# A change to a kernel

A Trainium2 kernel in raw Bass. Each change is traced through the code before it is run; then its result is given, and at the end why.

## The inputs

From the reference program:

~~~python
kernel_name = 'mk_hybrid_d4_jaxref_r8_8521d3'
~~~

The reference program's inputs, by name, type and shape:

~~~text
L0_attn_a_X: float32 [8, 512, 128]
L0_attn_a_Wq: float32 [128, 128]
L0_attn_a_Wv: float32 [128, 128]
L0_attn_a_q_norm_w: float32 [16, 8]
L0_attn_a_v_norm_w: float32 [16, 8]
L0_attn_b_Wq: float32 [128, 128]
L0_attn_b_Wk: float32 [128, 128]
L0_attn_b_Wv: float32 [128, 128]
L0_ffn_gate_w: float32 [8, 128]
L0_ffn_expert_bias: float32 [8]
L0_ffn_w_up: float32 [8, 512, 128]
L0_ffn_w_down: float32 [8, 128, 512]
L1_attn_a_Wqkv: float32 [128, 384]
L1_attn_a_bqkv: float32 [384]
L1_attn_a_Wout: float32 [128, 128]
L1_attn_a_bout: float32 [128]
L1_attn_b_Wk: float32 [128, 128]
L1_attn_b_Wq: float32 [128, 128]
L1_attn_b_Wv: float32 [128, 128]
L1_ffn_Wg: float32 [128, 8]
L1_ffn_bg: float32 [8]
L1_ffn_W1: float32 [8, 128, 512]
L1_ffn_b1: float32 [8, 512]
L1_ffn_W2: float32 [8, 512, 128]
L1_ffn_b2: float32 [8, 128]
L2_attn_a_Wq: float32 [128, 128]
L2_attn_a_bq: float32 [128]
L2_attn_a_Wk: float32 [128, 128]
L2_attn_a_bk: float32 [128]
L2_attn_a_Wv: float32 [128, 128]
L2_attn_a_bv: float32 [128]
L2_attn_a_Wo: float32 [128, 128]
L2_attn_a_bo: float32 [128]
L2_attn_b_w_qkv: float32 [128, 384]
L2_attn_b_w_proj: float32 [128, 128]
L2_attn_b_b_proj: float32 [128]
L2_attn_b_ln_gamma: float32 [128]
L2_attn_b_ln_beta: float32 [128]
L2_ffn_w_gate: float32 [352, 128]
L2_ffn_w_up: float32 [352, 128]
L2_ffn_w_down: float32 [128, 352]
L3_attn_a_qkv_w: float32 [384, 128]
L3_attn_a_qkv_b: float32 [384]
L3_attn_a_proj_w: float32 [128, 128]
L3_attn_a_proj_b: float32 [128]
L3_attn_b_w_norm_in: float32 [128]
L3_attn_b_w_norm_out: float32 [128]
L3_attn_b_router_w1: float32 [128, 64]
L3_attn_b_router_w2: float32 [64, 3]
L3_attn_b_router_b2: float32 [3]
L3_attn_b_ttt_w1: float32 [128, 32]
L3_attn_b_ttt_b1: float32 [32]
L3_attn_b_ttt_w2: float32 [32, 32]
L3_attn_b_ttt_b2: float32 [32]
L3_attn_b_lambdas: float32 [8]
L3_attn_b_slr_wq1: float32 [128, 32]
L3_attn_b_slr_wq2: float32 [128, 32]
L3_attn_b_slr_wk1: float32 [128, 32]
L3_attn_b_slr_wk2: float32 [128, 32]
L3_attn_b_slr_wv: float32 [128, 32]
L3_attn_b_slr_wo: float32 [32, 128]
L3_attn_b_slr_lam: float32 []
L3_attn_b_landmarks: float32 [64, 128]
L3_attn_b_mix_w: float32 [256, 128]
L3_attn_b_bus_compress: float32 [128, 128]
L3_attn_b_bus_expand: float32 [128, 128]
L3_attn_b_bus_publish: float32 [128, 128]
L3_ffn_w_gate: float32 [352, 128]
L3_ffn_w_up: float32 [352, 128]
L3_ffn_w_down: float32 [128, 352]
~~~

## The kernel

This version passes the check below. Parts that the changes do not touch are left out, as marked.

~~~python
import math
from contextlib import ExitStack
import numpy as np
import concourse.bass as bass
from concourse import mybir
FP32 = mybir.dt.float32
BF16 = mybir.dt.bfloat16
I32 = mybir.dt.int32
U32 = mybir.dt.uint32
ALU = mybir.AluOpType
ACT = mybir.ActivationFunctionType
AX = mybir.AxisListType
B, S, D = 8, 512, 128
# ... lines 14 to 16 left out
H, HD = 16, 8
# ... lines 18 to 32 left out
class Signal:
    def __init__(self, sem):
        self.sem, self.base, self.per = sem, PRIME, 0
    def begin(self, per):
        self.per = per
# ... lines 38 to 41 left out
    def upto(self, n):
        return self.base + n
    def end(self, rounds):
        self.base += rounds * self.per
class Chain:
    def __init__(self, signal, eng, i, passed=None):
        self.s, self.eng, self.i, self.k, self.passed = signal, eng, i, 0, passed
    def link(self, ins):
        self.k += 1
        ins.then_inc(self.s.sem, 1)
        self.eng.wait_ge(self.s.sem, self.s.at(self.i, self.k))
        if self.passed is not None:
            self.eng.sem_inc(self.passed, 1)
    def close(self):
        assert self.k <= self.s.per, (self.k, self.s.per)
        if self.s.per > self.k:
            self.eng.sem_inc(self.s.sem, self.s.per - self.k)
class Core:
    def __init__(self, nc, ctx):
        self.nc, self.ctx = nc, ctx
# ... lines 62 to 65 left out
    def begin(self, **per):
        out = []
        for name, n in per.items():
            s = self.signals[name]
            s.begin(n)
            out.append(s)
        return out
# ... lines 73 to 75 left out
class Landed:
    def __init__(self, core, name):
        self.sem, self.count = core.ctx.enter_context(core.nc.semaphore(name)), 0
# ... lines 79 to 108 left out
def load_stage(core, dram):
    nc = core.nc
    core.pool_passed = core.ctx.enter_context(nc.semaphore("pool_passed"))
    core.w = {}
    core.X = core.sb("X", [P, NT, D])
    core.XN = core.sb("XN", [P, NT, D])
    core.XNT = core.sb("XNT", [P, NT * P])
    core.identf = core.sb("identf", [P, P])
    core.identb = core.sb("identb", [P, P], BF16)
    core.mask_qk = core.sb("mask_qk", [P, P], BF16)
    core.mask_kq = core.sb("mask_kq", [P, P], BF16)
    core.pair_q = core.sb("pair_q", [P, P], BF16)
    core.pair_k = core.sb("pair_k", [P, P], BF16)
    core.ones_rows = core.sb("ones_rows", [24, S], BF16)
    core.pick_rows = core.sb("pick_rows", [3 * 32, B, P], BF16)
    core.keep_kq = core.sb("keep_kq", [P, P])
    core.ones = core.sb("ones", [P, P])
    core.iota8 = core.sb("iota8", [P, 8])
    core.minus_half = core.sb("minus_half", [P, 8])
    core.grid_base = core.sb("grid_base", [P, 1])
    core.w_inT = core.sb("w_inT", [P, 2 * HID])
    core.w_outT = core.sb("w_outT", [P, 3, D])
    core.onesb = core.sb("onesb", [P, P], BF16)
    core.earlier = core.sb("earlier", [P, P], BF16)
    core.rank8 = core.sb("rank8", [P, 8])
    core.tri8 = core.sb("tri8", [P, 8, 8])
    core.iota_blocks = core.sb("iota_blocks", [P, ROUTED])
    core.zeros = core.sb("zeros", [P, D])
    core.rows_in = nc.dram_tensor("rows_in", [2 * ROUTED * P, D], FP32).ap()
    core.rows_out = nc.dram_tensor("rows_out", [2 * ROUTED * P, D], FP32).ap()
    core.cleared = Landed(core, "rows_cleared")
    core.clears = 4
    core.scattered = [Landed(core, f"scattered{h}") for h in range(2)]
    core.fetched = [Landed(core, f"fetched{k}") for k in range(3)]
    core.stored = [Landed(core, f"rows_stored{h}") for h in range(2)]
    core.gathered = [Landed(core, f"gathered{b}") for b in range(B)]
    core.room_up = core.sb("room_up", [P, 8, S])
    core.room_down = core.sb("room_down", [P, 8, TB, D])
    core.pieces_stored = [Landed(core, f"{n}_pieces_stored") for n in "qk"]
    core.stack_ready = [Landed(core, f"stack_ready{half}") for half in range(2)]
    core.max_placed = [Landed(core, f"max_placed{half}") for half in range(2)]
    core.ones_placed = Landed(core, "ones_placed")
    core.loads2 = core.ctx.enter_context(nc.semaphore("weights2_loaded"))
    core.work_base = None
    made = core.ctx.enter_context(nc.semaphore("constants_made"))
    done = core.ctx.enter_context(nc.semaphore("x_loaded"))
    core.loads = core.ctx.enter_context(nc.semaphore("weights_loaded"))
    core.dram, core.loads2_count = dram, 0
    dram_now = {name: src for name, src in dram.items() if name not in LATER}
    core.loads_pending = 16 * (len(dram_now) - 1)
# ... lines 159 to 161 left out
    with nc.Block() as block:
        @block.sync
        def _(sp):
            sp.dma_start(core.X[:, :, :], token_view(dram["X"])).then_inc(done, 16)
            for name, src in dram_now.items():
                if name != "X":
                    dst = core.w[name][tuple(slice(0, x) for x in src.shape)]
                    sp.dma_start(dst, src).then_inc(core.loads, 16)
            sp.wait_ge(done, 16)
        @block.vector
        def _(dve):
            for s in core.signals.values():
                dve.sem_inc(s.sem, PRIME)
        @block.gpsimd
        def _(pool):
# ... lines 177 to 212 left out
            pool.memset(core.grid_base[:, :], GRID_BASE).then_inc(made, 1)
# ... lines 214 to 228 left out
def store_stage(core, out):
    nc = core.nc
    stored = core.ctx.enter_context(nc.semaphore("stored"))
    with nc.Block() as block:
        @block.sync
        def _(sp):
            sp.dma_start(token_view(out), core.X[:, :, :]).then_inc(stored, 16)
            sp.wait_ge(stored, 16)
def norm_stage(core, name, turned=True):
    nc = core.nc
    with ExitStack() as ctx:
# ... lines 240 to 242 left out
        rstd = ctx.enter_context(nc.sbuf_tensor(f"{name}_rstd", [P, 2, TB], FP32))
        ps = ctx.enter_context(nc.psum_tensor(f"{name}_ps", [P, 4, S], FP32))
        sig = core.begin(dve_step=1, stats_ready=1, rstd_ready=1, norm_ready=1, pool_norm_ready=1, normT_in_psum=1,
                         normT_ready=1)
        dve_step, stats_ready, rstd_ready, norm_ready, pool_norm_ready, normT_in_psum, normT_ready = sig
        block = ctx.enter_context(nc.Block())
# ... lines 249 to 251 left out
            def _(sp):
                sp.wait_ge(core.loads, pending)
# ... lines 254 to 260 left out
        def _(dve):
            ch = Chain(dve_step, dve, 0)
            for b in range(B + 1):
                u = b % 2
                if b < B:
                    for t in range(TB):
                        st = dve.bn_stats(stats[:, u, t, :], core.X[:, b * TB + t, :])
                    ch.link(st)
                    if b >= 2:
                        dve.wait_ge(pool_norm_ready.sem, pool_norm_ready.upto(b - 1))
                    for t in range(TB):
                        ag = dve.bn_aggr(mv[:, u, t, :], stats[:, u, t, :])
                    ch.link(ag)
                    dve.tensor_scalar(var[:, u, :], mv[:, u, :, 1], LN_EPS, None, ALU.add).then_inc(stats_ready.sem, 1)
                if b > 0:
                    normalise(dve, b - 1, (0, 1)).then_inc(norm_ready.sem, 1)
            dve_step.per = ch.k
        @block.gpsimd
        def _(pool):
            for b in range(B):
                u = b % 2
                pool.wait_ge(stats_ready.sem, stats_ready.upto(b + 1))
                if b >= 2:
                    pool.wait_ge(norm_ready.sem, norm_ready.upto(b - 1))
                pool.tensor_tensor(rstd[:, u, :], var[:, u, :], core.minus_half[:, 0:TB], ALU.pow).then_inc(rstd_ready.sem, 1)
                normalise(pool, b, (2, 3)).then_inc(pool_norm_ready.sem, 1)
        if turned:
            @block.tensor
            def _(pe):
                for b in range(B):
                    if b >= 4:
                        pe.wait_ge(normT_ready.sem, normT_ready.upto(b - 3))
                    pe.wait_ge(norm_ready.sem, norm_ready.upto(b + 1))
                    for t in range(TB):
                        if t == 2:
                            pe.wait_ge(pool_norm_ready.sem, pool_norm_ready.upto(b + 1))
                        tr = pe.transpose(ps[:, b % 4, t * P:(t + 1) * P], core.XN[:, b * TB + t, :], core.identf[:, :])
                    tr.then_inc(normT_in_psum.sem, 1)
            @block.scalar
            def _(act):
                for b in range(B):
                    act.wait_ge(normT_in_psum.sem, normT_in_psum.upto(b + 1))
                    act.activation(core.XNT[:, b * S:(b + 1) * S], ps[:, b % 4, :], ACT.Copy).then_inc(normT_ready.sem, 1)
    for s in sig[1:5]:
        s.per = B
    for s in sig[5:]:
        s.per = B * turned
    core.end(1, sig)
class RowNorm:
    def __init__(self, core, sb, banks, passes=1):
        self.core, self.banks, self.passes = core, banks, passes
# ... lines 312 to 316 left out
        self.sig = core.begin(row_stats_ready=B, row_rstd_ready=B, row_bias_ready=B, row_norm_ready=B, rowT_in_psum=B, rowT_ready=B)
# ... lines 318 to 336 left out
    def normalise(self, act, b):
        act.wait_ge(self.bias_ready.sem, self.bias_ready.upto(b + 1))
        for n in range(b % B * TB, (b % B + 1) * TB):
            e = act.activation(self.core.XN[:, n, :], self.core.X[:, n, :], ACT.Identity, bias=self.shift[:, n:n + 1],
                               scale=self.rstd[:, n:n + 1])
        e.then_inc(self.norm_ready.sem, 1)
    def normalise_tile(self, act, b, t):
# ... lines 344 to 346 left out
        e = act.activation(self.core.XN[:, n, :], self.core.X[:, n, :], ACT.Identity, bias=self.shift[:, n:n + 1],
                           scale=self.rstd[:, n:n + 1])
# ... lines 349 to 371 left out
def heads_attention_stage(core, name, w, wo=None, bo=None, qk_bias=None, v_bias=None, rope=None, eps=0.0,
                          out_norm=None, grouped=False, carry=False):
    nc = core.nc
    scale = 1.0 if grouped else 1.0 / math.sqrt(HD)
# ... lines 376 to 384 left out
    ALL = B * STEPS
# ... lines 386 to 391 left out
    with ExitStack() as ctx:
# ... lines 393 to 433 left out
        sig = core.begin(spare_ready=1, spare_read=1, first_piece=1, q_pieces_ready=1, k_pieces_ready=1, scores_ready=1, scores_read=1,
# ... lines 435 to 442 left out
        if grouped:
            flat_stored = own.enter_context(nc.semaphore(f"{name}_flat_stored"))
            regrouped = [own.enter_context(nc.semaphore(f"{name}_{n}_regrouped")) for n in "qk"]
        block = ctx.enter_context(nc.Block())
# ... lines 447 to 516 left out
        def _(sp):
            def store_pieces(n, a):
                sp.wait_ge(pieces_ready[a].sem, pieces_ready[a].upto(n + 1))
                if n >= 1:
                    for half in range(2):
                        sp.wait_ge(stack_ready[half].sem, stack_ready[half].after(4 * n))
# ... lines 523 to 526 left out
            def place_stack(n, half):
                for a in range(2):
                    sp.wait_ge(pieces_stored[a].sem, pieces_stored[a].after(PLACES * (n + 1)))
                if n >= 2:
                    sp.wait_ge(scoresT_ready.sem, scoresT_ready.upto((n - 2) * STEPS + (2 * half + 2) * L))
                for a, dst in enumerate((qs[n % 2], ks[n % 2])):
                    for hh in range(2):
                        sp.dma_start(dst[64 * hh:64 * hh + STACK, 4 * half:4 * half + 4, :],
                                     stack[a, :, 2 * hh + half].rearrange("k d c s -> k d (c s)")).then_inc(stack_ready[half].sem, 16)
            def place_max(n):
                b, half = n // 2, n % 2
                sp.wait_ge(spare_read.sem, spare_read.upto(use["max", n] + 1))
                for hh in range(2):
                    sp.dma_start(qs[b % 2][64 * hh + M_ROW:64 * hh + M_ROW + 3, 4 * half:4 * half + 4, :],
                                 mT[12 * hh:12 * hh + 12, :]).then_inc(max_placed[half].sem, 16)
# ... lines 542 to 678 left out
        def _(act):
            def exponentials(T, b, g, l):
# ... lines 681 to 685 left out
                act.activation(probs(n % 3, c, 0)[:, 2 * p:2 * p + 2, :], ps_t[:, :, 0:width[c]],
                               ACT.Exp, scale=scale).then_inc(probs_ready.sem, 1)
# ... lines 688 to 817 left out
        def _(dve):
# ... lines 819 to 828 left out
            def split_maxima(n):
                b, half = n // 2, n % 2
                dve.wait_ge(scores_read.sem, scores_read.upto(b * STEPS + (2 * half + 2) * L))
# ... lines 832 to 851 left out
            def subtract_first(what, n):
# ... lines 853 to 856 left out
                dve.tensor_tensor(turn[a][1][:, :], ps_x[:, :], piece[a][0][:, :], ALU.subtract).then_inc(spare_read.sem, 1)
# ... lines 858 to 957 left out
    spare_ready.per = spare_read.per = len(use)
    scores_ready.per = scores_read.per = scoresT_ready.per = probs_ready.per = ALL
    probs_kept.per = ALL * causal
    max_ready.per = 2 * B
    q_pieces_ready.per = k_pieces_ready.per = B
    first_piece.per = 2 * B * (rope is None and not grouped)
    pv_ready.per, pv_read.per = B * QUADS * NC, B * QUADS
    bias_added.per = B * out_normed
    stats_ready.per = rstd_ready.per = B * out_normed
    out_ready.per = B * (out_normed or grouped)
    out_read.per = B
    v_ready.per = B * grouped
# ... lines 970 to 976 left out
def batch_norm_stage(core, name):
    nc = core.nc
    with ExitStack() as ctx:
# ... lines 980 to 992 left out
        sig = core.begin(dve_step=1, stats_ready=1, out_ready=1, sum_ready=1, rstd_ready=1, row_bias_ready=1, norm_ready=B)
        dve_step, stats_ready, out_ready, sum_ready, rstd_ready, shift_ready, norm_ready = sig
        made = ctx.enter_context(nc.semaphore(f"{name}_made"))
        block = ctx.enter_context(nc.Block())
# ... lines 997 to 999 left out
        def _(dve):
            ch = Chain(dve_step, dve, 0)
            dve.memset(average[:, :], 1.0 / P).then_inc(made, 1)
            for b in range(B):
                for t in range(TB):
                    e = dve.bn_stats(stats[:, b, t, :], core.XN[:, b * TB + t, :])
            ch.link(e)
            for b in range(B):
                e = dve.bn_aggr(mv[:, b, :], stats[:, b, :, :].rearrange("p t s -> p (t s)"))
            ch.link(e)
            dve.tensor_copy(both[:, 0, :], mv[:, :, 0])
            ch.link(dve.tensor_tensor(sq[:, :], mv[:, :, 0], mv[:, :, 0], ALU.mult))
            dve.tensor_tensor(both[:, 1, :], sq[:, :], mv[:, :, 1], ALU.add).then_inc(stats_ready.sem, 1)
            dve.wait_ge(out_ready.sem, out_ready.upto(1))
            ch.link(dve.tensor_copy(mean[:, :, :], ps[:, :, :]))
            ch.link(dve.tensor_tensor(msq[:, :], mean[:, 0, :], mean[:, 0, :], ALU.mult))
            ch.link(dve.tensor_tensor(var[:, :], mean[:, 1, :], msq[:, :], ALU.subtract))
            dve.tensor_scalar(var[:, :], var[:, :], LN_EPS, None, ALU.add).then_inc(sum_ready.sem, 1)
            dve.wait_ge(rstd_ready.sem, rstd_ready.upto(1))
            dve.scalar_tensor_tensor(shift[:, :], mean[:, 0, :], -1.0, rstd[:, :], ALU.mult, ALU.mult).then_inc(shift_ready.sem, 1)
            for b in range(B):
                dve.wait_ge(norm_ready.sem, norm_ready.upto(b + 1))
                e = dve.tensor_tensor(batch(core.X, b), batch(core.X, b), batch(core.XN, b), ALU.add)
            ch.link(e)
            dve_step.per = ch.k
        @block.gpsimd
        def _(pool):
            pool.wait_ge(sum_ready.sem, sum_ready.upto(1))
            pool.tensor_tensor(rstd[:, :], var[:, :], core.minus_half[:, 0:1].broadcast_to([P, B]), ALU.pow).then_inc(rstd_ready.sem, 1)
        @block.tensor
        def _(pe):
            pe.wait_ge(made, 1)
            pe.wait_ge(stats_ready.sem, stats_ready.upto(1))
            pe.matmul(ps[:, :, :].rearrange("p a b -> p (a b)"), average[:, :], both[:, :, :].rearrange("p a b -> p (a b)"),
                      start=True, stop=True).then_inc(out_ready.sem, 1)
        @block.scalar
        def _(act):
            act.wait_ge(shift_ready.sem, shift_ready.upto(1))
            for b in range(B):
                act.activation(batch(core.XN, b), batch(core.XN, b), ACT.Identity, bias=shift[:, b:b + 1],
                               scale=rstd[:, b:b + 1]).then_inc(norm_ready.sem, 1)
    core.end(1, sig)
def single_head_attention_stage(core, name, w):
    nc = core.nc
    scale = 1.0 / math.sqrt(D)
    with ExitStack() as ctx:
# ... lines 1046 to 1062 left out
        sig = core.begin(dve_step=1, qT_in_psum=B + 1, qT_ready=B + 1, tokens_in_psum=B, v_ready=B, scores_ready=B * TB,
# ... lines 1064 to 1066 left out
        block = ctx.enter_context(nc.Block())
# ... lines 1068 to 1129 left out
        def _(act):
# ... lines 1131 to 1140 left out
            act.activation(wqk[:, :], ps_q[:, 0:D], ACT.Copy, scale=scale).then_inc(qT_ready.sem, 1)
# ... lines 1142 to 1159 left out
        def _(pool):
            for i in range(-2, B + 2):
                if 0 <= i + 2 < B:
                    rows.roots(pool, i + 2)
                if 0 <= i - 2 < B:
                    b = i - 2
                    pool.wait_ge(out_read.sem, out_read.upto(b + 1))
                    x = core.X[:, b * TB:(b + 1) * TB, :]
                    pool.tensor_tensor(x, x, y[b % 2][:, :, :], ALU.add).then_inc(out_added.sem, 1)
# ... lines 1169 to 1204 left out
def linear_attention_stage(core, name, w, masks, v_scale):
    nc = core.nc
    ROWS, WAVES = 4, 4
    ALL = B * WAVES
    with ExitStack() as ctx:
# ... lines 1210 to 1230 left out
        sig = core.begin(dve_step=1, v_zeroed=1, tokens_in_psum=1, squares_ready=1, sums_ready=1, roots_ready=1, v_ready=1,
# ... lines 1232 to 1236 left out
        block = ctx.enter_context(nc.Block())
# ... lines 1238 to 1324 left out
        def _(sp):
            for rows in (core.rows_in, core.rows_out):
                for k in range(core.clears // 2):
                    n = 2 * ROUTED * P // (core.clears // 2)
                    sp.dma_start(rows[k * n:(k + 1) * n, :].rearrange("(k p) d -> p k d", p=P),
                                 core.zeros[:, :].rearrange("p (a d) -> p a d", a=1).broadcast_to([P, n // P, D])).then_inc(core.cleared.sem, 16)
        @block.scalar
        def _(act):
            def squares(b):
# ... lines 1334 to 1336 left out
                act.activation(sq[:, :, :], ps_p[:, :, :], ACT.Square).then_inc(squares_ready.sem, 1)
# ... lines 1338 to 1348 left out
            def read_output(b):
                act.wait_ge(pv_ready.sem, pv_ready.upto((b + 1) * WAVES))
                act.activation(oT[:, :], ps_o[:, :], ACT.Copy, scale=v_scale).then_inc(oT_ready.sem, 1)
# ... lines 1352 to 1462 left out
    v_zeroed.per = 2
    kT_ready.per = scores_ready.per = scores_copied.per = upper_kept.per = lower_kept.per = pv_ready.per = ALL
    for s in (tokens_in_psum, squares_ready, sums_ready, roots_ready, v_ready, qT_in_psum, qT_ready, state_in_psum, state_ready,
              oT_ready, back_in_psum, out_ready, out_added):
        s.per = B
    core.end(1, sig)
def batch_attention_stage(core, name, w, bias, wo, bo):
    nc = core.nc
    scale = HD ** -0.5
    TURNS, HALF = TB, B // 2
# ... lines 1473 to 1475 left out
    with ExitStack() as ctx:
# ... lines 1477 to 1506 left out
        sig = core.begin(dve_step=1, pool_step=1, stats_ready=TURNS, rstd_ready=TURNS, shifted_ready=TURNS, norm_ready=TURNS,
# ... lines 1508 to 1514 left out
        block = ctx.enter_context(nc.Block())
# ... lines 1516 to 1539 left out
        def _(pe):
            def token_transposes(i):
                pe.wait_ge(norm_ready.sem, norm_ready.upto(i + 1))
                for n in range(2):
                    if i >= 1:
                        pe.wait_ge(xT_ready.sem, xT_ready.upto(2 * (i - 1) + n + 1))
# ... lines 1546 to 1550 left out
            def projections(i):
                if i == 0:
                    pe.wait_ge(weight_ready.sem, weight_ready.upto(2))
                for b in range(B):
                    if b % HALF == 0:
                        pe.wait_ge(xT_ready.sem, xT_ready.upto(2 * i + b // HALF + 1))
# ... lines 1557 to 1578 left out
            def att_transposes(i):
                pe.wait_ge(attn_ready.sem, attn_ready.upto(i + 1))
                for n in range(2):
                    pe.wait_ge(xT_ready.sem, xT_ready.upto(2 * min(i + 2, TURNS - 1) + n + 1))
# ... lines 1583 to 1608 left out
        def _(act):
            def normalise(i):
                act.wait_ge(shift_ready.sem, shift_ready.upto(i + 1))
                for b in range(B):
                    a = act.activation(core.XN[:, tile(b, i), :], core.X[:, tile(b, i), :], ACT.Identity,
                                       bias=shift[:, i, b:b + 1], scale=rstd[:, i, b:b + 1])
                a.then_inc(norm_ready.sem, 1)
            def read_tokens(i):
                if i >= 2:
                    act.wait_ge(proj_in_psum.sem, proj_in_psum.upto(B * (i - 1)))
                for n in range(2):
                    act.wait_ge(xT_in_psum.sem, xT_in_psum.upto(2 * i + n + 1))
                    act.activation(xT[i % 2][:, HALF * n:HALF * (n + 1), :], ps_t[n][:, :, :], ACT.Copy).then_inc(xT_ready.sem, 1)
# ... lines 1622 to 1627 left out
            def exponentials(i):
                act.wait_ge(scores_ready.sem, scores_ready.upto(i + 1))
                x = e[i % 2][:, :, :, :]
                act.activation(x, x, ACT.Exp, scale=scale).then_inc(probs_ready.sem, 1)
# ... lines 1632 to 1691 left out
        def _(dve):
# ... lines 1693 to 1709 left out
            def scores(i):
# ... lines 1711 to 1720 left out
                dve.tensor_tensor(e[i % 2][:, :, :, :], sc[:, :, :, :],
                                  top[:, :, :].rearrange("p b (h a) -> p b h a", a=1).broadcast_to([P, B, H, B]),
                                  ALU.subtract).then_inc(scores_ready.sem, 1)
# ... lines 1724 to 1776 left out
def mixer_stage(core, name, w, meanT):
    nc = core.nc
    DH, SLOTS, NR = 32, 64, 3
    RMS_EPS = 1.1920929e-07
    scale, land_scale = 1.0 / math.sqrt(DH), 1.0 / math.sqrt(D)
    ALL = NT
    with ExitStack() as ctx:
# ... lines 1784 to 1830 left out
        sig = core.begin(dve_step=1, pool_step=1, stats_ready=1, rstd_ready=1, norm_ready=1, pool_norm_ready=1, normT_in_psum=1,
# ... lines 1832 to 1841 left out
        started = ctx.enter_context(nc.semaphore(f"{name}_started"))
        block = ctx.enter_context(nc.Block())
# ... lines 1844 to 1959 left out
        def _(act):
# ... lines 1961 to 1984 left out
            def read_context(b):
# ... lines 1986 to 1990 left out
                act.activation(ctxT[:, :], ps_x[:, :], ACT.Copy, scale=weight[:, b:b + 1]).then_inc(context_ready.sem, 1)
# ... lines 1992 to 1999 left out
            def route_hidden():
                act.wait_ge(route_in_psum.sem, route_in_psum.upto(1))
                act.activation(hidden[:, :], ps_x[0:SLOTS, 0:B], ACT.Silu, scale=1.0 / S).then_inc(silu_ready.sem, 1)
# ... lines 2003 to 2043 left out
        def _(pool):
# ... lines 2045 to 2091 left out
            pool_step.per = ch.k
        @block.vector
        def _(dve):
            ch = Chain(dve_step, dve, 0)
# ... lines 2096 to 2108 left out
            def rescale(b):
# ... lines 2110 to 2113 left out
                for t in range(TB):
                    e = dve.tensor_scalar(xr[u][:, t, :], core.X[:, b * TB + t, :], mv[:, u, t, 0:1], rstd[:, u, 1, t:t + 1],
                                          ALU.subtract, ALU.mult)
# ... lines 2117 to 2191 left out
            dve_step.per = ch.k
# ... lines 2193 to 2195 left out
        s.per = B
    for s in (scores_ready, max_ready, probs_ready, ratio_ready, diag_ready, attn_ready, attnT_in_psum, attnT_ready):
        s.per = ALL
    route_in_psum.per = 4
    core.end(1, sig)
def bus_stage(core, name, w, meanT):
    nc = core.nc
    with ExitStack() as ctx:
# ... lines 2204 to 2211 left out
        in_psum = ctx.enter_context(nc.semaphore(f"{name}_in_psum"))
        copied = ctx.enter_context(nc.semaphore(f"{name}_copied"))
        block = ctx.enter_context(nc.Block())
        @block.tensor
        def _(pe):
            pe.matmul(ps_c[:, :], w["l3b_bus"][:, 0:D], meanT[:, :], start=True, stop=True).then_inc(in_psum, 1)
            pe.wait_ge(copied, 1)
            pe.matmul(ps_p[:, :], w["l3b_bus"][:, D:2 * D], summary[:, :], start=True, stop=True).then_inc(in_psum, 1)
            pe.wait_ge(copied, 2)
            for b in range(B):
                mm = pe.matmul(ps_y[:, b, :], published[:, b, :], w["l3b_bus"][:, 2 * D:3 * D], start=True, stop=True)
            mm.then_inc(in_psum, 1)
        @block.vector
        def _(dve):
            dve.wait_ge(in_psum, 1)
            dve.tensor_copy(summary[:, :], ps_c[:, :]).then_inc(copied, 1)
            dve.wait_ge(in_psum, 2)
            dve.tensor_copy(published[:, :, :], ps_p[:, :].rearrange("p (b a) -> p b a", a=1).broadcast_to([P, B, P])).then_inc(copied, 1)
            dve.wait_ge(in_psum, 3)
            dve.tensor_scalar(y[:, :, :], ps_y[:, :, :], 0.1, None, ALU.mult).then_inc(copied, 1)
            dve.wait_ge(copied, 3)
            x = core.X[:, :, :].rearrange("p (b t) d -> p b t d", b=B)
            dve.tensor_tensor(x, x, y[:, :, :].rearrange("p b (a d) -> p b a d", a=1).broadcast_to([P, B, TB, D]),
                              ALU.add).then_inc(copied, 1)
def routed_experts_stage(core, name, w, bias, up, down, top2=False, b1=None, b2=None):
    nc = core.nc
    NE, NC = 8, 4
    K = 2 if top2 else 1
    HALVES, HT = 2, NT // 2
    HB = HT * K + NE
    GROUP = 4
    HG = HB // GROUP
    ALL, RING = HALVES * HG, 3
    TILES = B // HALVES
    with ExitStack() as ctx:
# ... lines 2247 to 2262 left out
        blocks = sb("blocks", [P, HALVES, NE])
        upto = sb("upto", [P, HALVES, NE, NE])
# ... lines 2265 to 2295 left out
        sig = core.begin(dve_step=1, proj_in_psum=1, shifted_ready=1, exp_ready=1, chosen_ready=1, counts_in_psum=1, slots_ready=1,
                         owners_ready=1, b1_ready=1, xT_in_psum=1, xT_ready=1, up_ready=1, act_ready=1, down_ready=1, down_read=1,
                         stats_ready=1, roots_ready=1, own_up_ready=1)
        (dve_step, proj_in_psum, shifted_ready, exp_ready, chosen_ready, counts_in_psum, slots_ready, owners_ready, b1_ready,
         xT_in_psum, xT_ready, up_ready, act_ready, down_ready, down_read, stats_ready, roots_ready, own_up_ready) = sig
        cleared, scattered, fetched, stored, gathered = core.cleared, core.scattered, core.fetched, core.stored, core.gathered
        rows_in, rows_out = core.rows_in, core.rows_out
        block = ctx.enter_context(nc.Block())
# ... lines 2304 to 2315 left out
        def _(sp):
            def fetch(G):
                if G % HG == 0:
                    sp.wait_ge(scattered[G // HG].sem, scattered[G // HG].after(HT * K))
                if G >= RING:
                    sp.wait_ge(xT_in_psum.sem, xT_in_psum.upto(G - RING + 1))
                sp.dma_start(x_in[G % RING][:, :, :], group_rows(rows_in, G)).then_inc(fetched[G % RING].sem, 16)
            def store(G):
                sp.wait_ge(down_read.sem, down_read.upto(G + 1))
                sp.dma_start(group_rows(rows_out, G), y[G % 2][:, :, :]).then_inc(stored[G % 2].sem, 16)
            for G in range(RING - 1):
                fetch(G)
            for G in range(ALL):
                if G + RING - 1 < ALL:
                    fetch(G + RING - 1)
                store(G)
        @block.gpsimd
        def _(pool):
            for b in range(B):
                rows.roots(pool, b)
            pool.wait_ge(cleared.sem, 16 * core.clears)
            def scatter(h):
                for t in range(h * HT, (h + 1) * HT):
                    for k in range(K):
                        if h > 0:
                            pool.wait_ge(up_ready.sem, up_ready.upto((h - 1) * HB + (t - h * HT) * K + k + 1))
                        pool.indirect_dma_start(rows_in[:, :], bass.IndirectOffsetOnAxis(slot_u[k][:, t:t + 1], 0),
                                                core.XN[:, t, :], None).then_inc(scattered[h].sem, 16)
            def gather(h):
                for k in range(2):
                    pool.wait_ge(stored[k].sem, stored[k].after(HG * (h + 1) // 2))
                for t in range(h * HT, (h + 1) * HT):
                    for k in range(K):
                        if h + 1 < HALVES:
                            pool.wait_ge(up_ready.sem, up_ready.upto((h + 1) * HB + (t - h * HT) * K + k + 1))
                        pool.indirect_dma_start(back[h][k][:, t - h * HT, :], None, rows_out[:, :],
                                                bass.IndirectOffsetOnAxis(slot_u[k][:, t:t + 1], 0)).then_inc(gathered[t // TB].sem, 16)
            pool.wait_ge(slots_ready.sem, slots_ready.upto(1))
            scatter(0)
            scatter(1)
            gather(0)
            gather(1)
        @block.tensor
        def _(pe):
# ... lines 2360 to 2378 left out
            def transposes(G):
                pe.wait_ge(fetched[G % RING].sem, fetched[G % RING].after(G // RING + 1))
                if G >= 2:
                    pe.wait_ge(xT_ready.sem, xT_ready.upto(G - 1))
# ... lines 2383 to 2386 left out
            def up_product(j):
                G, k = j // GROUP, j % GROUP
                owners[j] = pe.value_load(owner_i[0:1, j:j + 1], min_val=0, max_val=NE - 1)
                if k == 0:
                    pe.wait_ge(xT_ready.sem, xT_ready.upto(G + 1))
                pe.wait_ge(own_up_ready.sem, own_up_ready.upto(j + 1))
                if j >= 4:
                    pe.wait_ge(act_ready.sem, act_ready.upto(j - 3))
# ... lines 2395 to 2397 left out
                mm.then_inc(up_ready.sem, 1)
            def down_product(j):
                G, k = j // GROUP, j % GROUP
                e = owners.pop(j)
                pe.wait_ge(act_ready.sem, act_ready.upto(j + 1))
# ... lines 2403 to 2424 left out
        def _(act):
# ... lines 2426 to 2438 left out
            for j in range(ALL * GROUP):
                act.wait_ge(up_ready.sem, up_ready.upto(j + 1))
# ... lines 2441 to 2444 left out
                else:
                    for c in range(NC):
                        a = act.activation(hT[j % 3][:, c, :], ps_u[j % 4][:, c, :], ACT.Gelu,
                                           bias=b1_block[:, j // HB, j % HB, c:c + 1])
                a.then_inc(act_ready.sem, 1)
# ... lines 2450 to 2456 left out
        def _(dve):
            ch = Chain(dve_step, dve, 0)
# ... lines 2459 to 2471 left out
            ch.link(dve.tensor_tensor(logits[:, :, :], ps_l[:, :, :],
                                      bias[:, :].rearrange("p (a e) -> p a e", a=1).broadcast_to([P, NT, NE]), ALU.add))
            if top2:
                ch.link(dve.tensor_reduce(row_max[:, :], logits[:, :, :], AX.X, ALU.max))
                dve.tensor_tensor(logits[:, :, :], logits[:, :, :], over_experts(row_max[:, :]), ALU.subtract).then_inc(shifted_ready.sem, 1)
# ... lines 2477 to 2496 left out
            ch.link(dve.tensor_reduce(blocks[:, :, :], over[:, :, :, :], AX.X, ALU.add))
            for h in range(HALVES):
                e = dve.tensor_tensor(upto[:, h, :, :], blocks[:, h, :].rearrange("p (a e) -> p a e", a=1).broadcast_to([P, NE, NE]),
# ... lines 2500 to 2502 left out
            ch.link(dve.tensor_tensor(base[:, :, :], block_end[:, :, :], blocks[:, :, :], ALU.subtract))
# ... lines 2504 to 2546 left out
            def read_xT(G):
                dve.wait_ge(xT_in_psum.sem, xT_in_psum.upto(G + 1))
                if G >= 2:
                    dve.wait_ge(up_ready.sem, up_ready.upto((G - 1) * GROUP))
                dve.tensor_copy(xT[G % 2][:, :, :], ps_t[G % 2][:, :, :]).then_inc(xT_ready.sem, 1)
# ... lines 2552 to 2556 left out
            def combine(b):
# ... lines 2558 to 2583 left out
                for t in range(TB):
                    e = dve.tensor_scalar(part[0][:, t, :], part[0][:, t, :], mv[:, t, 0:1], rstd[:, t:t + 1], ALU.subtract, ALU.mult)
                ch.link(e)
                ch.link(dve.tensor_tensor(xb, xb, part[0], ALU.add))
            def fetch_up(j):
                if j >= 3:
                    dve.wait_ge(up_ready.sem, up_ready.upto(j - 2))
# ... lines 2591 to 2607 left out
            dve_step.per = ch.k
    shifted_ready.per = exp_ready.per = int(top2)
    b1_ready.per = int(b1 is not None)
    xT_in_psum.per = xT_ready.per = down_read.per = ALL
    own_up_ready.per = up_ready.per = act_ready.per = down_ready.per = ALL * GROUP
    stats_ready.per = roots_ready.per = B * top2
    core.end(1, sig)
# ... lines 2615 to 2625 left out
        def _(sp):
            for name, room in ((f"{layer}_up", core.room_up), (f"{layer}_down", core.room_down)):
                core.w[name] = room
                src = core.dram[name]
                sp.dma_start(room[tuple(slice(0, x) for x in src.shape)], src).then_inc(core.loads2, 16)
                core.loads2_count += 16
# ... lines 2632 to 2640 left out
BLOCK = 16
HID = 352
CHUNKS = ((0, 128), (128, 256), (256, 352))
GRID_BASE = 1.2 * 2.0 ** 22
GRID_SCALE = math.sqrt(0.8 * 2.0 ** 22) / 2.12
def quantize(ch, dve, out, x, v, power, scale, inv):
    rows, blocks = scale.shape
    def wide(s):
        return s.rearrange("p (n a) -> p n a", a=1).broadcast_to([rows, blocks, BLOCK])
    ch.link(dve.tensor_reduce(scale, x, AX.X, ALU.max, apply_absolute_value=True))
    ch.link(dve.tensor_scalar(scale, scale, 1.0 / 6.0, 1e-12, ALU.mult, ALU.max))
    ch.link(dve.reciprocal(inv, scale))
    ch.link(dve.tensor_scalar(inv, inv, 1.0 - 2.0 ** -23, None, ALU.mult))
    ch.link(dve.tensor_tensor(v, x, wide(inv), ALU.mult))
# ... lines 2655 to 2657 left out
    ch.link(dve.tensor_tensor(v, v, power, ALU.subtract))
    return dve.tensor_tensor(out, v, wide(scale), ALU.mult)
def quantized_weights_stage(core, name, w_in, w_out):
# ... lines 2661 to 2663 left out
    with ExitStack() as ctx:
# ... lines 2665 to 2670 left out
        scale = sb("scale", [P, 64])
# ... lines 2672 to 2674 left out
        sig = core.begin(dve_step=32, quant_ready=2, quantT_in_psum=1)
        dve_step, quant_ready, quantT_in_psum = sig
        block = ctx.enter_context(nc.Block())
        @block.vector
        def _(dve):
            ch = Chain(dve_step, dve, 0)
            quantize(ch, dve, a[0:R, :, :], w_in[0:R, :, :].rearrange("p t (n c) -> p (t n) c", c=BLOCK),
                     v[0:R, :, :], power[0:R, :, :], scale[0:R, :], inv[0:R, :]).then_inc(quant_ready.sem, 1)
            dve.wait_ge(quant_ready.sem, quant_ready.at(0, 1))
            quantize(ch, dve, b[:, :, :], w_out[:, :].rearrange("p (n c) -> p n c", c=BLOCK),
                     v[:, 0:22, :], power[:, 0:22, :], scale[:, 0:22], inv[:, 0:22]).then_inc(quant_ready.sem, 1)
            dve.wait_ge(quantT_in_psum.sem, quantT_in_psum.at(0, 1))
            for n in range(2):
                dve.tensor_copy(w_inT[:, n * HID:(n + 1) * HID], ps_in[n][:, :])
            for c, (lo, hi) in enumerate(CHUNKS):
                dve.tensor_copy(w_outT[0:hi - lo, c, :], ps_out[c][0:hi - lo, :])
            ch.close()
        @block.tensor
        def _(pe):
            pe.wait_ge(quant_ready.sem, quant_ready.at(0, 2))
            aw = a[:, :, :].rearrange("p (t n) c -> p t (n c)", t=8)
            for t in range(8):
                pe.transpose(ps_in[t // 4][:, (t % 4) * R:(t % 4 + 1) * R], aw[0:R, t, :], core.identf[0:R, 0:R])
            bw = b[:, :, :].rearrange("p n c -> p (n c)")
            for c, (lo, hi) in enumerate(CHUNKS):
                tr = pe.transpose(ps_out[c][0:hi - lo, :], bw[:, lo:hi], core.identf[:, :])
            tr.then_inc(quantT_in_psum.sem, 1)
    core.end(1, sig)
def quantized_ffn_stage(core, name):
# ... lines 2704 to 2706 left out
    ALL = NT // T2
    NX, NH = T2 * D // BLOCK, T2 * HID // BLOCK
    W = T2 * P
    with ExitStack() as ctx:
# ... lines 2711 to 2714 left out
        x_scale = [sb(f"x_scale{u}", [P, 2 * NX]) for u in range(2)]
        x_inv = [sb(f"x_inv{u}", [P, 2 * NX]) for u in range(2)]
        x_v = [sb(f"x_v{u}", [P, NX, BLOCK]) for u in range(2)]
        x_step = [sb(f"x_step{u}", [P, NX, BLOCK]) for u in range(2)]
        xq = [sb(f"xq{u}", [P, T2, D]) for u in range(2)]
        xT = [sb(f"xT{u}", [P, W]) for u in range(2)]
        sg = [sb(f"sg{u}", [P, HID]) for u in range(T2)]
        h = sb("h", [P, T2, HID])
        scale = [sb(f"scale{u}", [P, NH]) for u in range(2)]
        inv = sb("inv", [P, NH])
        v = [sb(f"v{u}", [P, NH, BLOCK]) for u in range(2)]
        square = [sb(f"square{u}", [P, NH, BLOCK]) for u in range(2)]
        hq = [sb(f"hq{u}", [P, T2, HID]) for u in range(2)]
        hT = [sb(f"hT{u}", [P, 3, W]) for u in range(2)]
        ps_x = psum("ps_x", [P, W])
# ... lines 2730 to 2741 stand in the diff
        def blocks(x):
            return x.rearrange("p t (n c) -> p (t n) c", c=BLOCK)
        def x_tiles(u):
# ... lines 2745 to 2774 stand in the diff
            def scales_x(b):
                sc, i = x_scale[b % 2][:, :], x_inv[b % 2][:, :]
                if b >= 2:
                    dve.wait_ge(xq_ready.sem, xq_ready.upto(2 * (b - 1)))
                ch.link(dve.tensor_reduce(sc, blocks(core.XN[:, b * TB:(b + 1) * TB, :]), AX.X, ALU.max, apply_absolute_value=True))
# ... lines 2780 to 2785 stand in the diff
                    dve.tensor_tensor(h[:, t, :], sg[t][:, :], ps_g[t][:, 1, 0:HID], ALU.mult).then_inc(mul_done.sem, 1)
            def divide_h(u):
                dve.wait_ge(mul_done.sem, mul_done.upto((u + 1) * T2))
                sc, i = scale[u % 2][:, :], inv[:, :]
                ch.link(dve.tensor_reduce(sc, blocks(h[:, :, :]), AX.X, ALU.max, apply_absolute_value=True))
                ch.link(dve.tensor_scalar(sc, sc, 1.0 / 6.0, 1e-12, ALU.mult, ALU.max))
                ch.link(dve.reciprocal(i, sc))
                ch.link(dve.tensor_scalar(i, i, 1.0 - 2.0 ** -23, None, ALU.mult))
                dve.tensor_tensor(v[u % 2][:, :, :], blocks(h[:, :, :]), wide(i, NH), ALU.mult).then_inc(v_ready.sem, 1)
            def round_h(u):
                dve.wait_ge(squares_ready.sem, squares_ready.upto(u + 1))
                if u >= 2:
                    dve.wait_ge(quantT_in_psum.sem, quantT_in_psum.upto(2 * (u - 1)))
                x, q = v[u % 2][:, :, :], square[u % 2][:, :, :]
                ch.link(dve.scalar_tensor_tensor(x, q, GRID_BASE, x, ALU.add, ALU.add))
                ch.link(dve.scalar_tensor_tensor(x, q, GRID_BASE, x, ALU.add, ALU.subtract, reverse1=True))
                dve.tensor_tensor(blocks(hq[u % 2][:, :, :]), x, wide(scale[u % 2][:, :], NH), ALU.mult).then_inc(quant_ready.sem, 1)
            def add(u):
                x = core.X[:, u * T2:(u + 1) * T2, :]
                dve.wait_ge(out_ready.sem, out_ready.upto(u + 1))
# ... lines 2806 to 2819 stand in the diff
            add(ALL - 1)
            dve_step.per = ch.k
        @block.tensor
        def _(pe):
            def transpose_x(u):
                pe.wait_ge(xq_ready.sem, xq_ready.upto(u + 1))
                if u >= 1:
                    pe.wait_ge(xT_ready.sem, xT_ready.upto(u))
                for t in range(T2):
                    tr = pe.transpose(ps_x[:, t * P:(t + 1) * P], xq[u % 2][:, t, :], core.identf[:, :])
                tr.then_inc(xqT_in_psum.sem, 1)
            def input_products(u):
                pe.wait_ge(xT_ready.sem, xT_ready.upto(u + 1))
                for t in range(T2):
                    if u >= 1:
                        pe.wait_ge(mul_done.sem, mul_done.upto((u - 1) * T2 + t + 1))
# ... lines 2836 to 2838 left out
                    mm.then_inc(up_ready.sem, 1)
# ... lines 2840 to 2859 left out
                transpose_x(u)
                input_products(u)
            transpose_x(3)
            for u in range(ALL):
                transpose_h(u)
                if u + 3 < ALL:
                    input_products(u + 3)
                output_products(u)
                if u + 4 < ALL:
                    transpose_x(u + 4)
        @block.scalar
# ... lines 2871 to 2879 stand in the diff
            def read_xT(u):
                act.wait_ge(xqT_in_psum.sem, xqT_in_psum.upto(u + 1))
                if u >= 2:
                    act.wait_ge(up_ready.sem, up_ready.upto((u - 1) * T2))
                act.activation(xT[u % 2][:, :], ps_x[:, :], ACT.Copy).then_inc(xT_ready.sem, 1)
            def gates(u):
                for t in range(T2):
                    act.wait_ge(up_ready.sem, up_ready.upto(u * T2 + t + 1))
                    act.activation(sg[t][:, :], ps_g[t][:, 0, 0:HID], ACT.Silu).then_inc(act_ready.sem, 1)
            def read_hT(u):
                act.wait_ge(quantT_in_psum.sem, quantT_in_psum.upto(2 * u + 1))
                if u >= 2:
                    act.wait_ge(out_ready.sem, out_ready.upto(u - 1))
                act.activation(hT[u % 2][:, 0:2, :], ps_h[:, 0, :].rearrange("p (c s) -> p c s", s=W),
                               ACT.Copy).then_inc(quantT_ready.sem, 1)
                act.wait_ge(quantT_in_psum.sem, quantT_in_psum.upto(2 * u + 2))
                lo, hi = CHUNKS[2]
                act.activation(hT[u % 2][0:hi - lo, 2, :], ps_h[0:hi - lo, 1, 0:W], ACT.Copy).then_inc(quantT_ready.sem, 1)
            steps_x(0)
            steps_x(1)
            read_xT(0)
# ... lines 2901 to 2918 stand in the diff
                    gates(u + 3)
    x_inv_ready.per = B
    for s in (x_v_ready, x_step_ready, xq_ready, xqT_in_psum, xT_ready, v_ready, squares_ready, quant_ready, out_ready, out_read):
        s.per = ALL
    for s in (up_ready, act_ready, mul_done, quantT_in_psum, quantT_ready):
        s.per = 2 * ALL
    core.end(1, sig)
def layer2_ffn(core, name, first):
    if first:
        quantized_weights_stage(core, name + "_w", core.w["l2f_in"], core.w["l2f_out"])
# ... lines 2929 to 2935 left out
def attention_program(nc, dram, out, stages):
    with ExitStack() as ctx:
        core = Core(nc, ctx)
        for name in SIGNALS:
            core.signals[name] = Signal(ctx.enter_context(nc.semaphore(name)))
# ... lines 2941 to 2998 left out
def lay_out(a):
# ... lines 3000 to 3006 left out
    hh, half, d, c4 = np.meshgrid(np.arange(2), np.arange(2), np.arange(HD), np.arange(4), indexing="ij")
    head = 2 * (4 * half + c4) + hh
# ... lines 3009 to 3017 left out
    ch = np.arange(D)
# ... lines 3019 to 3079 left out
~~~

## The check

Each version is built for the chip and then run in the instruction-level simulator with its race detector on. The run must end, and the outputs must be finite and agree with the reference within bounds. A version can fail by a data race, a semaphore race, a deadlock, NaN or inf, wrong values, a read of memory that it has not written, or a refusal by the build. The simulator fills memory that was never written with NaN and refuses most reads of bytes that still belong to an earlier tile.

## Change 1, to the kernel above

~~~diff
--- before.py
+++ after.py
@@ -2730,12 +2730,11 @@
         ps_g = [psum(f"ps_g{n}", [P, 2, S]) for n in range(T2)]
         ps_h = psum("ps_h", [P, 2, S])
         ps_o = psum("ps_o", [P, T2, D])
-        sig = core.begin(dve_step=1, pool_step=1, x_inv_ready=1, x_v_ready=1, x_step_ready=1, xq_ready=1, xqT_in_psum=1, xT_ready=1,
+        sig = core.begin(dve_step=1, x_inv_ready=1, x_v_ready=1, x_step_ready=1, xq_ready=1, xqT_in_psum=1, xT_ready=1,
                          up_ready=1, act_ready=1, mul_done=1, v_ready=1, squares_ready=1, quant_ready=1, quantT_in_psum=1,
                          quantT_ready=1, out_ready=1, out_read=1)
-        (dve_step, pool_step, x_inv_ready, x_v_ready, x_step_ready, xq_ready, xqT_in_psum, xT_ready, up_ready, act_ready, mul_done,
+        (dve_step, x_inv_ready, x_v_ready, x_step_ready, xq_ready, xqT_in_psum, xT_ready, up_ready, act_ready, mul_done,
          v_ready, squares_ready, quant_ready, quantT_in_psum, quantT_ready, out_ready, out_read) = sig
-        x_squared = ctx.enter_context(nc.semaphore(f"{name}_x_squared"))
         block = ctx.enter_context(nc.Block())
         def wide(s, n):
             return s.rearrange("p (n a) -> p n a", a=1).broadcast_to([P, n, BLOCK])
@@ -2745,30 +2744,6 @@
             return core.XN[:, u * T2:(u + 1) * T2, :]
         def half(u):
             return slice(u % 2 * NX, (u % 2 + 1) * NX)
-        @block.gpsimd
-        def _(pool):
-            ch = Chain(pool_step, pool, 0)
-            def divide_x(u):
-                pool.wait_ge(x_inv_ready.sem, x_inv_ready.upto(u // 2 + 1))
-                if u >= 2:
-                    pool.wait_ge(xq_ready.sem, xq_ready.upto(u - 1))
-                pool.tensor_tensor(x_v[u % 2][:, :, :], blocks(x_tiles(u)), wide(x_inv[u // 2 % 2][:, half(u)], NX),
-                                   ALU.mult).then_inc(x_v_ready.sem, 1)
-            def round_x(u):
-                pool.wait_ge(x_step_ready.sem, x_step_ready.upto(u + 1))
-                if u >= 2:
-                    pool.wait_ge(xqT_in_psum.sem, xqT_in_psum.upto(u - 1))
-                x, p = x_v[u % 2][:, :, :], x_step[u % 2][:, :, :]
-                ch.link(pool.tensor_tensor(x, x, p, ALU.add))
-                ch.link(pool.tensor_tensor(x, x, p, ALU.subtract))
-                pool.tensor_tensor(blocks(xq[u % 2][:, :, :]), x, wide(x_scale[u // 2 % 2][:, half(u)], NX),
-                                   ALU.mult).then_inc(xq_ready.sem, 1)
-            divide_x(0)
-            for u in range(ALL):
-                if u + 1 < ALL:
-                    divide_x(u + 1)
-                round_x(u)
-            pool_step.per = ch.k
         @block.vector
         def _(dve):
             ch = Chain(dve_step, dve, 0)
@@ -2780,6 +2755,21 @@
                 ch.link(dve.tensor_scalar(sc, sc, 1.0 / 6.0, 1e-12, ALU.mult, ALU.max))
                 ch.link(dve.reciprocal(i, sc))
                 dve.tensor_scalar(i, i, 1.0 - 2.0 ** -23, None, ALU.mult).then_inc(x_inv_ready.sem, 1)
+            def divide_x(u):
+                if u >= 2:
+                    dve.wait_ge(xq_ready.sem, xq_ready.upto(u - 1))
+                dve.wait_ge(x_inv_ready.sem, x_inv_ready.upto(u // 2 + 1))
+                dve.tensor_tensor(x_v[u % 2][:, :, :], blocks(x_tiles(u)), wide(x_inv[u // 2 % 2][:, half(u)], NX),
+                                  ALU.mult).then_inc(x_v_ready.sem, 1)
+            def round_x(u):
+                dve.wait_ge(x_step_ready.sem, x_step_ready.upto(u + 1))
+                if u >= 2:
+                    dve.wait_ge(xqT_in_psum.sem, xqT_in_psum.upto(u - 1))
+                x, q = x_v[u % 2][:, :, :], x_step[u % 2][:, :, :]
+                ch.link(dve.scalar_tensor_tensor(x, q, GRID_BASE, x, ALU.add, ALU.add))
+                ch.link(dve.scalar_tensor_tensor(x, q, GRID_BASE, x, ALU.add, ALU.subtract, reverse1=True))
+                dve.tensor_tensor(blocks(xq[u % 2][:, :, :]), x, wide(x_scale[u // 2 % 2][:, half(u)], NX),
+                                  ALU.mult).then_inc(xq_ready.sem, 1)
             def multiply(u):
                 for t in range(T2):
                     dve.wait_ge(act_ready.sem, act_ready.upto(u * T2 + t + 1))
@@ -2806,14 +2796,25 @@
                 dve.tensor_tensor(x, x, ps_o[:, :, :], ALU.add).then_inc(out_read.sem, 1)
             scales_x(0)
             scales_x(1)
+            divide_x(0)
+            divide_x(1)
+            for u in range(4):
+                round_x(u)
+                divide_x(u + 2)
+                if u == 1:
+                    scales_x(2)
             multiply(0)
             divide_h(0)
             for u in range(ALL):
                 if u + 1 < ALL:
                     multiply(u + 1)
                     divide_h(u + 1)
-                if u % 2 == 0 and u // 2 + 2 < B:
-                    scales_x(u // 2 + 2)
+                if u + 4 < ALL:
+                    round_x(u + 4)
+                if u % 2 == 1 and u // 2 + 3 < B:
+                    scales_x(u // 2 + 3)
+                if u + 6 < ALL:
+                    divide_x(u + 6)
                 round_h(u)
                 if u >= 1:
                     add(u - 1)
@@ -2871,9 +2872,7 @@
         def _(act):
             def steps_x(u):
                 act.wait_ge(x_v_ready.sem, x_v_ready.upto(u + 1))
-                act.activation(x_step[u % 2][:, :, :], x_v[u % 2][:, :, :], ACT.Square, scale=GRID_SCALE).then_inc(x_squared, 1)
-                act.wait_ge(x_squared, u + 1)
-                act.activation(x_step[u % 2][:, :, :], x_step[u % 2][:, :, :], ACT.Identity, bias=core.grid_base[:, :]).then_inc(x_step_ready.sem, 1)
+                act.activation(x_step[u % 2][:, :, :], x_v[u % 2][:, :, :], ACT.Square, scale=GRID_SCALE).then_inc(x_step_ready.sem, 1)
             def squares(u):
                 act.wait_ge(v_ready.sem, v_ready.upto(u + 1))
                 act.activation(square[u % 2][:, :, :], v[u % 2][:, :, :], ACT.Square, scale=GRID_SCALE).then_inc(squares_ready.sem, 1)
@@ -2901,18 +2900,18 @@
             gates(0)
             steps_x(2)
             read_xT(1)
+            steps_x(3)
             squares(0)
             gates(1)
-            steps_x(3)
             read_xT(2)
             squares(1)
             gates(2)
             for u in range(ALL):
+                if u + 4 < ALL:
+                    steps_x(u + 4)
                 if u + 3 < ALL:
                     read_xT(u + 3)
                 read_hT(u)
-                if u + 4 < ALL:
-                    steps_x(u + 4)
                 if u + 2 < ALL:
                     squares(u + 2)
                 if u + 3 < ALL:
~~~

### Trace

1. Hunks in order.
 - Signals: `pool_step` leaves `core.begin` and the tuple, and the semaphore `x_squared` is dropped.
 - Pool block: `divide_x` and `round_x` leave GpSimd, and no gpsimd block remains in the printed stage.
 - Vector helpers: `divide_x(u)` and `round_x(u)` appear on VectorE, touching `x_v`, `x_step`, `x_inv`, `x_scale`, `xq` and signals `x_inv_ready`, `x_v_ready`, `x_step_ready`, `xqT_in_psum`, `xq_ready`.
 - Vector order: a prologue of divides, rounds and `scales_x(2)` is added. In the main loop come `round_x(u + 4)`, `scales_x(u // 2 + 3)` on odd u, and `divide_x(u + 6)`.
 - Scalar `steps_x`: one Square with `GRID_SCALE`; the Identity with `grid_base` goes.
 - Scalar order: `steps_x(3)` moves ahead of `squares(0)`, and `steps_x(u + 4)` moves to the top of the loop.

2. Sizes. T2's definition is left out, but `ps_h[:, 0, :].rearrange("p (c s) -> p c s", s=W)` fills two chunks from S = 512 columns, so W = 256 and T2 = 2. NT is B*S/128 = 32 and TB is 4, hence ALL = 16 and NX = 16. Tile pair u belongs to batch u // 2, which agrees with `x_inv[u // 2 % 2]` and `half(u)`.

3. Signals. `upto(n)` is `base + n`, independent of `per`. With the Pool block gone, `x_v_ready` and `xq_ready` are raised only by the Vector helpers, once per u. `x_inv_ready` is raised only by the last line of `scales_x(b)`, once per b. The closing `x_inv_ready.per = B` fits eight calls. Removing `x_squared` takes both its increment and its wait, so nothing dangles.

4. Arithmetic of the new rounding. Is the grid base still added? ACT now leaves q = (GRID_SCALE*x)^2 in `x_step`. The first op computes (q + GRID_BASE) + x. The second, with `reverse1=True`, computes x - (q + GRID_BASE). That is the old add and subtract of p, and the same pair as in `round_h`. Both operands are SBUF fp32 starting at partition 0, so no quadrant mismatch arises. This closes.

5. Same-engine hazards on VectorE. The Trainium skill's VectorE page warns that DRAIN does not make a same-engine read-after-write safe. The two rounding ops are linked through `ch.link`, which waits. The third raises `xq_ready`, and `divide_x(u + 2)` waits for `xq_ready.upto(u + 1)` before overwriting `x_v[u % 2]`. `divide_x` waits for `x_inv_ready` before reading `x_inv`. `round_x` waits for `x_step_ready`, which follows ACT's read of `x_v`. Reuse of `xq` is closed by `xqT_in_psum.upto(u - 1)`. These are ordered.

6. Vector prologue by hand, counting `x_inv_ready` above its base.
 - `scales_x(0)`, `scales_x(1)`: count 2.
 - `divide_x(0)`, `divide_x(1)` need 1: met.
 - u=0: `round_x(0)`, then `divide_x(2)` needs 2 and `xq_ready` 1: met.
 - u=1: `round_x(1)`, `divide_x(3)` needs 2 and `xq_ready` 2: met. `scales_x(2)` waits for `xq_ready` 2, met, and the count becomes 3. It overwrites `x_inv[0]` and `x_scale[0]`, whose readers for u = 0, 1 have finished.
 - u=2: `round_x(2)`, `divide_x(4)` needs 4 // 2 + 1 = 3: met.
 - u=3: `round_x(3)`, `divide_x(5)` needs 3: met.
 The count stands at 3.

7. Could the prologue stick on another engine? `round_x(2)` needs ACT's `steps_x(2)`, which follows `read_xT(0)` and `gates(0)`. Those need `transpose_x(0)` and `input_products(0)`; the latter has no `mul_done` wait at u = 0. `round_x(3)` needs `steps_x(3)`, now directly after `read_xT(1)`, which needs `transpose_x(1)`. By the printed tail of the PE loop, that comes after `input_products(0)`. No `multiply` is needed yet. Had `steps_x(3)` remained after `squares(0)`, it would have needed `divide_h(0)`, so that move matters. The prologue is free.

8. Main loop, u=0. `multiply(1)` follows `gates(1)`, for which `input_products(1)` waits for `mul_done` from `multiply(0)`, already issued. `divide_h(1)` proceeds. `round_x(4)` needs `steps_x(4)`, at the top of ACT's loop after `squares(1)` and `gates(2)`. `squares(1)` has `divide_h(1)`, and `gates(2)` needs `input_products(2)`, whose `mul_done` comes from `multiply(1)`. `round_x(4)` also needs `xqT_in_psum` 3, from `transpose_x(2)`. All are obtainable.

9. Next in the same trip: `if u % 2 == 1 and u // 2 + 3 < B:` is false at u = 0, so `scales_x` is not called. Then `if u + 6 < ALL:` gives `divide_x(6)`. Its line is `dve.wait_ge(x_inv_ready.sem, x_inv_ready.upto(u // 2 + 1))` with 6 // 2 + 1 = 4. Is a fourth increment already issued? Only `scales_x(0)`, `(1)` and `(2)` have been. `scales_x(3)` is called at loop u = 1, since 1 // 2 + 3 = 3, on the same VectorE queue and after this wait.

10. Might anything else raise `x_inv_ready` to base + 4? The only increment in the stage is in `scales_x`, and the old Pool block only waited on it. The base is carried by `core.end`, and earlier use adds exactly what `per` counts, so no surplus is available. VectorE therefore waits for its own later instruction. PE then waits for `mul_done` or `quant_ready`, and ACT for `quantT_in_psum` from `transpose_h(0)`, since `round_h(0)` sits behind `divide_x(6)`.

11. Later trips, for completeness. At odd u the order within a trip would serve: u = 1 runs `scales_x(3)` and then `divide_x(7)`, which needs 4. At every even u up to 8, `divide_x(u + 6)` needs u // 2 + 4 while only u // 2 + 3 calls precede it. The last, u = 8, wants 8 with 7 issued. The scales calls trail by one trip throughout.

12. Weighing. Arithmetic, buffer reuse and the removed semaphores close. The finding at `divide_x(6)` depends on no timing: an in-order engine waits for value 4 while the fourth increment lies behind it. Nothing traced before it yields a race or bad values. The forecast is a deadlock in the first trip of the quantized FFN's Vector loop.

Verdict before the run: it deadlocks (chance of passing: 2 in 100).

### Result

The version deadlocked.

~~~text
DeadlockException: Deadlock detected!
simulate(): machine quiescent with 34 timeline(s) still parked — deadlock:
  core 0 I-38668: parked on SemWait { wait: SyncWait { sync_type: semaphore, id: 172, ant_name: Some("x_inv_ready"), wait_mode: sem_ge_imm, wait_value: Some(12), wait_reg: None }, receive_overhead_ns: 7 }
  core 0 I-39188: parked on SemWait { wait: SyncWait { sync_type: semaphore, id: 139, ant_name: Some("quant_ready"), wait_mode: sem_ge_imm, wait_value: Some(11), wait_reg: None }, receive_overhead_ns: 29 }
[cut]
~~~

## Trying a fix

Steps 9 and 10 found this: `x_inv_ready` parked at 12, likely base 8 plus 4, is `divide_x(6)`; `quant_ready` at 11 is likely the transpose of the first pair. The message is cut. The odd-trip condition on `scales_x(u // 2 + 3)` is at fault; that call can run on even trips, before `divide_x`.

~~~diff
--- before.py
+++ after.py
@@ -2812,5 +2812,5 @@
                 if u + 4 < ALL:
                     round_x(u + 4)
-                if u % 2 == 1 and u // 2 + 3 < B:
+                if u % 2 == 0 and u // 2 + 3 < B:
                     scales_x(u // 2 + 3)
                 if u + 6 < ALL:
~~~

At even u, `scales_x(u // 2 + 3)` brings the count to u // 2 + 4, which `divide_x(u + 6)` and the following odd trip need; u = 8 issues the eighth call. The earlier call waits for `xq_ready` at u + 4, already supplied by rounds through u + 3, so the scale buffers are free. The main risk is a later fault in left-out PE lines that the deadlock hid; the printed waits show no cycle. Chance of passing: 91 in 100.

The patched version passed the check.

The run confirms that moving `scales_x(u // 2 + 3)` to even trips ends the deadlock in the simulator; the patched version was not run on a chip. It cures the fault and adds no wait: only the place of the call changes. It gives up the odd-trip placement, and no other part of the change. The prologue's three calls needed no mending. The base of 8 and the reading of `quant_ready` in the try rest on left-out lines, and both are marked there as likely.

## Why change 1 failed

The rule comes from the code: an engine's wait on a signal that only that engine raises must be met by increments it issued earlier. Before the change, `divide_x` waited on GpSimd's queue, so VectorE could still reach the `scales_x` call that would release it.

A chip would hang too: the Trainium skill's PSUM page calls the VectorE queue strict FIFO, and its hang page lists unsatisfiable semaphore waits.

The trace in hindsight. The forecast was right. Steps 9 and 10 decided it, and step 11's even-trip count holds when recounted. Steps 7, 8 and 10 leaned on PE lines left out, and step 2 took 128 partitions without its printed definition. The passing run, which leaves VectorE's prologue unchanged, settles that the prologue completes, and the first result's `quant_ready` entry agrees with step 10's account of PE. The trace named no second fault, and the patched version keeps the arithmetic and buffer waits it closed.

To carry over. When a producer and consumer from two engines are merged onto one in-order queue, count the producer calls issued before each wait, separately for each kind of trip, as for even and odd trips here.
